# A change to a kernel

A Trainium2 kernel in Tile for eight cores. Each change is traced through the code before it is run; then its result is given, and at the end why.

## The reference

~~~python
import numpy as np
import jax
import jax.numpy as jnp
def _softmax(x, axis=-1):
    return jax.nn.softmax(x, axis=axis)
def _gelu(x):
    return jax.nn.gelu(x, approximate=True)
def _silu(x):
    return jax.nn.silu(x)
def _sigmoid(x):
    return jax.nn.sigmoid(x)
def _layernorm(x, axis=-1, eps=1e-05):
    m = jnp.mean(x, axis=axis, keepdims=True)
    v = jnp.var(x, axis=axis, keepdims=True)
    return (x - m) / jnp.sqrt(v + eps)
def _scatter_add(tgt, idx, src, axis=0):
    return tgt.at[idx].add(src)
def _segment_sum(src, seg, n):
    return jax.ops.segment_sum(src, seg, n)
kernel_name = 'mk_xattn_ffn_d1_seqx_r8_7d802f'
def setup_float32(seed: int=0):
    np.random.seed(seed)
    _w = jnp.asarray
    def _rec_inputs():
        import jax
        import jax.numpy as jnp
        _rk = jax.random.key(0)
        x = 7.22e-05 + 1 * jax.random.normal(jax.random.fold_in(_rk, 1), (8, 56, 128), jnp.float32)
        _lenS = 56 - jax.random.randint(jax.random.fold_in(_rk, 7), (8,), 0, max(1, 56 // 4) + 1, jnp.int32)
        _lenS2 = 1500 - jax.random.randint(jax.random.fold_in(_rk, 8), (8,), 0, max(1, 1500 // 4) + 1, jnp.int32)
        _ctx_768P = jax.random.normal(jax.random.fold_in(_rk, 11), (8, 16, 96), jnp.float32)
        _ctx_768c = jax.random.dirichlet(jax.random.fold_in(_rk, 511), 0.3 * jnp.ones((16,), jnp.float32), (8, 1500))
        _ctx_768t = jnp.einsum('bsk,bkd->bsd', _ctx_768c, _ctx_768P)
        _ctx_768t = _ctx_768t * jax.lax.rsqrt(jnp.mean(jnp.square(_ctx_768t)) + 1e-12) * 0.953939
        ctx_768 = 2.09791e-05 + 1.00001 * (_ctx_768t + 0.3 * jax.random.normal(jax.random.fold_in(_rk, 611), (8, 1500, 96), jnp.float32))
        return (x, ctx_768)
    x, ctx_768 = _rec_inputs()
    def _L0_xattn_setup():
        import jax, jax.numpy as jnp
        import numpy as np
        HEADS = 8
        DIM_HEAD = 64
        SCALE = DIM_HEAD ** (-0.5)
        key = jax.random.key(0)
        ks = jax.random.split(key, 7)
        b, n, m = (4, 256, 128)
        qd, cd, inner = (128, 96, HEADS * DIM_HEAD)
        s = lambda fan_in: 1.0 / np.sqrt(fan_in)
        return {'x': jax.random.normal(ks[0], (b, n, qd), jnp.float32), 'context': jax.random.normal(ks[1], (b, m, cd), jnp.float32), 'Wq': jax.random.normal(ks[2], (qd, inner), jnp.float32) * s(qd), 'Wk': jax.random.normal(ks[3], (cd, inner), jnp.float32) * s(cd), 'Wv': jax.random.normal(ks[4], (cd, inner), jnp.float32) * s(cd), 'Wout': jax.random.normal(ks[5], (inner, qd), jnp.float32) * s(inner), 'bout': jax.random.normal(ks[6], (qd,), jnp.float32) * 0.01}
    _L0_xattn_all = _L0_xattn_setup()
    _L0_xattn_in = {k: v for k, v in _L0_xattn_all.items() if k in ('Wq', 'Wk', 'Wv', 'Wout', 'bout')}
    del _L0_xattn_all
    def _L0_ffn_setup():
        import jax, jax.numpy as jnp
        import numpy as np
        QMAX = 127.0
        def _ste_round(v):
            return v + jax.lax.stop_gradient(jnp.round(v) - v)
        def _act_fake_quant(x, clip_factor):
            scale = jax.nn.sigmoid(clip_factor) * jnp.max(jnp.abs(x)) / QMAX
            return jnp.clip(_ste_round(x / scale), -QMAX - 1.0, QMAX) * scale
        def _weight_fake_quant(w):
            scale = jnp.max(jnp.abs(w), axis=1, keepdims=True) / QMAX
            return jnp.clip(_ste_round(w / scale), -QMAX - 1.0, QMAX) * scale
        key = jax.random.key(0)
        k1, k2, k3, k4 = jax.random.split(key, 4)
        B, S, H, I = (8, 1024, 128, 352)
        return {'x': jax.random.normal(k1, (B, S, H), dtype=jnp.float32), 'clip_x': jnp.full((1,), 4.0, dtype=jnp.float32), 'clip_down': jnp.full((1,), 4.0, dtype=jnp.float32), 'w_gate': jax.random.normal(k2, (I, H), dtype=jnp.float32) * 0.02, 'w_up': jax.random.normal(k3, (I, H), dtype=jnp.float32) * 0.02, 'w_down': jax.random.normal(k4, (H, I), dtype=jnp.float32) * 0.02}
    _L0_ffn_all = _L0_ffn_setup()
    _L0_ffn_in = {k: v for k, v in _L0_ffn_all.items() if k in ('clip_x', 'clip_down', 'w_gate', 'w_up', 'w_down')}
    del _L0_ffn_all
    return {'x': x, 'ctx_768': ctx_768, 'L0_xattn_Wq': _L0_xattn_in['Wq'], 'L0_xattn_Wk': _L0_xattn_in['Wk'], 'L0_xattn_Wv': _L0_xattn_in['Wv'], 'L0_xattn_Wout': _L0_xattn_in['Wout'], 'L0_xattn_bout': _L0_xattn_in['bout'], 'L0_ffn_clip_x': _L0_ffn_in['clip_x'], 'L0_ffn_clip_down': _L0_ffn_in['clip_down'], 'L0_ffn_w_gate': _L0_ffn_in['w_gate'], 'L0_ffn_w_up': _L0_ffn_in['w_up'], 'L0_ffn_w_down': _L0_ffn_in['w_down']}
def reference_float32(x, ctx_768, L0_xattn_Wq, L0_xattn_Wk, L0_xattn_Wv, L0_xattn_Wout, L0_xattn_bout, L0_ffn_clip_x, L0_ffn_clip_down, L0_ffn_w_gate, L0_ffn_w_up, L0_ffn_w_down):
    import jax
    import jax.numpy as jnp
    def _L0_xattn_ref(x, context, Wq, Wk, Wv, Wout, bout):
        import jax, jax.numpy as jnp
        import numpy as np
        HEADS = 8
        DIM_HEAD = 64
        SCALE = DIM_HEAD ** (-0.5)
        b, n, _ = x.shape
        m = context.shape[1]
        q = (x @ Wq).reshape(b, n, HEADS, DIM_HEAD)
        k = (context @ Wk).reshape(b, m, HEADS, DIM_HEAD)
        v = (context @ Wv).reshape(b, m, HEADS, DIM_HEAD)
        sim = jnp.einsum('bihd,bjhd->bhij', q, k) * SCALE
        attn = jax.nn.softmax(sim, axis=-1)
        out = jnp.einsum('bhij,bjhd->bihd', attn, v).reshape(b, n, HEADS * DIM_HEAD)
        return out @ Wout + bout
    def _L0_ffn_ref(x, clip_x, clip_down, w_gate, w_up, w_down):
        import jax, jax.numpy as jnp
        import numpy as np
        QMAX = 127.0
        def _ste_round(v):
            return v + jax.lax.stop_gradient(jnp.round(v) - v)
        def _act_fake_quant(x, clip_factor):
            scale = jax.nn.sigmoid(clip_factor) * jnp.max(jnp.abs(x)) / QMAX
            return jnp.clip(_ste_round(x / scale), -QMAX - 1.0, QMAX) * scale
        def _weight_fake_quant(w):
            scale = jnp.max(jnp.abs(w), axis=1, keepdims=True) / QMAX
            return jnp.clip(_ste_round(w / scale), -QMAX - 1.0, QMAX) * scale
        xq = _act_fake_quant(x, clip_x[0])
        gate = jnp.einsum('bsh,ih->bsi', xq, _weight_fake_quant(w_gate))
        up = jnp.einsum('bsh,ih->bsi', xq, _weight_fake_quant(w_up))
        h = _act_fake_quant(jax.nn.silu(gate) * up, clip_down[0])
        return jnp.einsum('bsi,hi->bsh', h, _weight_fake_quant(w_down))
    x = x + _L0_xattn_ref(_layernorm(x, axis=-1), ctx_768, L0_xattn_Wq, L0_xattn_Wk, L0_xattn_Wv, L0_xattn_Wout, L0_xattn_bout)
    x = x + _L0_ffn_ref(_layernorm(x, axis=-1), L0_ffn_clip_x, L0_ffn_clip_down, L0_ffn_w_gate, L0_ffn_w_up, L0_ffn_w_down)
    return x
_drawn_inputs = setup_float32
def setup_float32(seed=0):
    import zlib
    import numpy as np
    out = dict(_drawn_inputs(seed))
    spreads = {}
    factors = {'L0_xattn_bout': 5.997,
     'L0_ffn_w_gate': 5.712,
     'L0_ffn_w_up': 5.062,
     'L0_ffn_w_down': 5.111}
    for name, (base, spread) in spreads.items():
        noise = np.random.default_rng([zlib.crc32(name.encode()), seed]).standard_normal(out[name].shape)
        drawn = base * np.exp(spread * noise) if base else spread * noise
        out[name] = jnp.asarray(drawn.astype(out[name].dtype))
    for name, factor in factors.items():
        out[name] = (out[name] * factor).astype(out[name].dtype)
    return out
def setup_inputs():
    return {k: jnp.asarray(v).astype(jnp.bfloat16) for k, v in setup_float32(0).items()}
def reference(**inputs):
    out = reference_float32(**{k: v.astype(jnp.float32) for k, v in inputs.items()})
    return jax.tree.map(lambda v: v.astype(jnp.bfloat16), out)
~~~

## The kernel

This version passes the check below.

~~~python
import struct
from concourse import bass, mybir
from concourse.libnrt import PhysicalAddress, get_dma_mask_from_physical, logical_to_physical_core_id
F32 = mybir.dt.float32
BF = mybir.dt.bfloat16
FH = mybir.dt.float16
I32 = mybir.dt.int32
ALU = mybir.AluOpType
ACT = mybir.ActivationFunctionType
AX = mybir.AxisListType
ENG = mybir.EngineType
PSUM = bass.MemoryType.PSUM
N = 56
D = 128
CD = 96
H = 8
KP = 125
NJ = 12
EPS = 1e-5
HALF = 1536.0
HK = 700
TINY = 1e-18
CH = 112
ONES2 = struct.unpack("f", struct.pack("I", 0x3F803F80))[0]
SHIFT = 24.0
ZLO = 1.0
ZHI = 60000.0
CORES = 8
def input_shard_spec():
    batch = (("core_a", "core_b", "hbm"), None, None)
    return {"x": batch, "ctx_768": batch}
def kernel(tc, ins, outs):
    nc = tc.nc
    sb_cm = tc.tile_pool(name="sb", bufs=1)
    wk_cm = tc.tile_pool(name="wk", bufs=2)
    sim_cm = tc.tile_pool(name="ps_sim", bufs=4, space=PSUM)
    acc_cm = tc.tile_pool(name="ps_acc", bufs=2, space=PSUM)
    tp_cm = tc.tile_pool(name="ps_tp", bufs=2, space=PSUM)
    with sb_cm as sb, wk_cm as wk, sim_cm as ps_sim, acc_cm as ps_acc, tp_cm as ps_tp:
        kernel(nc, tc, ins, outs[0], sb, wk, ps_sim, ps_acc, ps_tp)
def kernel(nc, tc, ins, out, sb, wk, ps_sim, ps_acc, ps_tp):
    pe, act, dve, pool = nc.tensor, nc.scalar, nc.vector, nc.gpsimd
    def T(shape, dt, name):
        return sb.tile(shape, dt, name=name, tag=name)
    def PT(shape, dt, name):
        return ps_tp.tile(shape, dt, name=name, tag="tp")
    def PS(shape, dt, name):
        return ps_sim.tile(shape, dt, name=name, tag="sp")
    def PA(shape, dt, name):
        return ps_acc.tile(shape, dt, name=name, tag="acc")
    M1 = T([128, CORES, 1], F32, "M1")
    M2 = T([128, CORES, 1], F32, "M2")
    oall = T([N // 2, 7, 2, D], BF, "oall")
    warm = T([128, 128], BF, "warm")
    dve.memset(warm[:].bitcast(F32), 0.0)
    dve.memset(oall[:].rearrange("n b t d -> n (b t d)").bitcast(F32), 0.0)
    identf = T([128, 128], F32, "identf")
    pool.memset(identf[:], 1.0)
    pool.affine_select(out=identf[:], in_=identf[:], pattern=[[-1, 128]], compare_op=ALU.is_equal,
                       fill=0.0, base=0, channel_multiplier=1)
    x_sb = T([N, D], BF, "x_sb")
    xp = T([N, D], BF, "xp")
    wq = T([D, 512], BF, "wq")
    wkk = T([CD, 512], BF, "wkk")
    ctx = T([KP, NJ, CD], BF, "ctx")
    wv = T([CD, 512], BF, "wv")
    wo = T([128, 4, D], BF, "wo")
    w2 = T([128, 6, D], BF, "w2")
    wd = T([D, 352], BF, "wd")
    bb = T([N, D], BF, "bb")
    clips = T([128, 2], BF, "clips")
    with tc.collective(replica_groups=[list(range(CORES))], shared_outs=[M1[:], M2[:], oall[:]], sems=3) as cc, \
            tc.manual_schedule(engines={ENG.PE, ENG.Activation, ENG.DVE, ENG.Pool, ENG.SP}):
        nc.sync.dma_start(out=x_sb[:], in_=ins["x"][0])
        ctx_src = ins["ctx_768"][0].rearrange("(p j) d -> p j d", j=NJ)
        act.dma_start(out=wkk[:], in_=ins["L0_xattn_Wk"][:, :])
        nc.sync.dma_start(out=wq[:], in_=ins["L0_xattn_Wq"][:, :])
        nc.sync.dma_start(out=ctx[:, 0:4, :], in_=ctx_src[:, 0:4, :])
        nc.sync.dma_start(out=ctx[:, 4:12, :], in_=ctx_src[:, 4:12, :])
        nc.sync.dma_start(out=wv[:], in_=ins["L0_xattn_Wv"][:, :])
        nc.sync.dma_start(out=wo[:], in_=ins["L0_xattn_Wout"].rearrange("(c p) d -> p c d", p=128))
        for t in range(2):
            nc.sync.dma_start(out=xp[28 * t:28 * t + 28, :], in_=ins["x"][0].rearrange("(e t) d -> t e d", t=2)[t])
        for k, nm in enumerate(("L0_ffn_w_gate", "L0_ffn_w_up")):
            src = ins[nm][:, :]
            nc.sync.dma_start(out=w2[:, 3 * k:3 * k + 3, :],
                              in_=bass.AP(src.tensor, src.offset, [[D, 128], [CH * D, 3], [1, D]]))
        for lo in (0, 176):
            nc.sync.dma_start(out=wd[:, lo:lo + 176], in_=ins["L0_ffn_w_down"][:, lo:lo + 176])
        act.preload_act_table_set("natural_log_exp_and_others")
        epsc = T([N, 1], F32, "epsc")
        dve.memset(epsc[:], EPS)
        epsd = T([N, 1], F32, "epsd")
        dve.memset(epsd[:], EPS * D * D)
        ident = T([128, 128], BF, "ident")
        dve.tensor_copy(ident[:], identf[:])
        identh = T([128, 128], FH, "identh")
        dve.tensor_copy(identh[:], identf[:])
        ctxT = T([CD + 1, NJ * KP], BF, "ctxT")
        dve.memset(ctxT[CD:CD + 1, 0:HK].bitcast(F32), ONES2)
        qk = T([CD + 1, 8, N], FH, "qk")
        ones112 = T([112, 1], FH, "ones112")
        ctx1 = T([KP, NJ, 98], BF, "ctx1")
        pool.memset(qk[CD:CD + 1, :, :].rearrange("p h n -> p (h n)"), -SHIFT)
        pool.memset(ctx1[:, :, CD:98], 1.0)
        pool.dma_start(out=clips[:, 0:1], in_=ins["L0_ffn_clip_x"][:].partition_broadcast(128))
        pool.dma_start(out=clips[:, 1:2], in_=ins["L0_ffn_clip_down"][:].partition_broadcast(128))
        pool.dma_start(out=bb[:], in_=ins["L0_xattn_bout"][:].partition_broadcast(N))
        pool.memset(ones112[:], 1.0)
        def heat(n, pool_of=PT):
            wps = pool_of([128, 128], F32, "wps")
            for k in range(n):
                pe.matmul(wps[:], lhsT=warm[:], rhs=warm[:], start=True, stop=True)
        heat(23, PA)
        st = T([N, 6], F32, "st")
        dve.bn_stats(out=st[:], in_=x_sb[:])
        mv = T([N, 2], F32, "mv")
        dve.bn_aggr(out=mv[:], in_=st[:])
        lv = T([N, 1], F32, "lv")
        act.activation(out=lv[:], in_=mv[:, 1:2], func=ACT.Ln, bias=epsc[:])
        rs = T([N, 1], F32, "rs")
        act.activation(out=rs[:], in_=lv[:], func=ACT.Exp, scale=-0.5)
        xn = T([N, D], FH, "xn")
        dve.tensor_scalar(out=xn[:], in0=x_sb[:], scalar1=mv[:, 0:1], scalar2=None, op0=ALU.subtract)
        dve.memset(ctxT[CD:CD + 1, HK:].bitcast(F32), ONES2)
        rsd = T([N, N], FH, "rsd")
        dve.tensor_scalar(out=rsd[:], in0=identh[0:N, 0:N], scalar1=rs[:], scalar2=None, op0=ALU.mult)
        pwk = PT([128, 4, CD], BF, "pwk")
        for c in range(4):
            pe.transpose(pwk[:, c, :], wkk[:, 128 * c:128 * c + 128], ident[0:CD, 0:CD])
        wkT = T([128, 4, CD], BF, "wkT")
        act.copy(wkT[:], pwk[:])
        heat(3, PA)
        def ctx_group(g, pool_of):
            pc = pool_of([CD, 4, 128], BF, "pc%d" % g)
            for k in range(4):
                pe.transpose(pc[:, k, 0:KP], ctx[:, 4 * g + k, :], ident[0:KP, 0:KP])
            return pc
        def ctx_out(copy, g, pc):
            copy(ctxT[0:CD, 500 * g:500 * g + 500].rearrange("p (j n) -> p j n", j=4), pc[:, :, 0:KP])
        pxn = PT([D, N], F32, "pxn")
        pe.matmul(pxn[:], lhsT=xn[:], rhs=rsd[:], start=True, stop=True)
        xnT = T([D, N], FH, "xnT")
        dve.tensor_copy(xnT[:].rearrange("d (t e) -> d t e", t=2), pxn[:].rearrange("d (e t) -> d t e", t=2))
        pc0 = ctx_group(0, PS)
        pool.tensor_copy(ctx1[:, 0:4, 0:CD], ctx[:, 0:4, :])
        pool.tensor_copy(ctx1[:, 4:12, 0:CD], ctx[:, 4:12, :])
        qT = T([128, 4, N], FH, "qT")
        pq = [PT([128, 2, N], F32, "pq%d" % k) for k in range(2)]
        for c in range(4):
            pe.matmul(pq[c // 2][:, c % 2, :], lhsT=wq[:, 128 * c:128 * c + 128], rhs=xnT[:], start=True, stop=True)
        pc1 = ctx_group(1, PS)
        def keep_q(copy, s, k):
            rows = slice(64 * s, 64 * s + 64)
            copy(qT[rows, 2 * k:2 * k + 2], pq[k][rows])
        def fold_k(s, pqk):
            for c in range(4):
                pe.matmul(pqk[c], lhsT=wkT[64 * s:64 * s + 64, c, :], rhs=qT[64 * s:64 * s + 64, c, :],
                          start=True, stop=True)
        keep_q(dve.tensor_copy, 0, 0)
        keep_q(act.copy, 0, 1)
        keep_q(dve.tensor_copy, 1, 0)
        keep_q(dve.tensor_copy, 1, 1)
        ctx_out(act.copy, 0, pc0)
        pk = [PA([CD, 2, N], F32, "pk%d" % k) for k in range(2)]
        fold_k(0, [pk[c // 2][:, c % 2, :] for c in range(4)])
        dve.tensor_copy(qk[0:CD, 0:2, :], pk[0][:])
        act.copy(qk[0:CD, 2:4, :], pk[1][:])
        pwv = PT([128, 4, CD], BF, "pwv")
        for c in range(4):
            pe.transpose(pwv[:, c, :], wv[:, 128 * c:128 * c + 128], ident[0:CD, 0:CD])
        wvT = T([128, 4, CD], BF, "wvT")
        ctx_out(act.copy, 1, pc1)
        dve.tensor_copy(wvT[:], pwv[:])
        def sims(hf, i):
            sp = PS([KP, 448], F32, "sp")
            for k in range(2):
                j = 2 * i + k
                pe.matmul(sp[:, 224 * k:224 * k + 224], lhsT=ctxT[:, KP * j:KP * j + KP],
                          rhs=qk[:, 4 * hf:4 * hf + 4, :].rearrange("p c n -> p (c n)"), start=True, stop=True)
            pr = wk.tile([KP, 448], FH, name="pr", tag="pr", bufs=8)
            act.activation(out=pr[:], in_=sp[:], func=ACT.Exp, scale=0.125)
            return pr
        def accumulators(hf):
            if hf == 0:
                t = PA([112, 2, CD + 1], F32, "acc0")
                return [t[:, c, :] for c in range(2)]
            return [PA([112, CD + 1], F32, "acc10"), PT([112, CD + 1], F32, "acc11")]
        def pv(hf, acc, pr, i):
            for c in (1, 0):
                for k in range(2):
                    j = 2 * i + k
                    lo = 224 * k + 112 * c
                    pe.matmul(acc[c][:], lhsT=pr[:, lo:lo + 112], rhs=ctx1[:, j, 0:97],
                              start=(j == 0 and (c == 1 or hf == 1)), stop=(j == NJ - 1), skip_group_check=True)
        on = [[T([112, CD], FH, "on%d%d" % (k, c)) for c in range(2)] for k in range(2)]
        ot = [[T([CD, 112], FH, "ot%d%d" % (k, c)) for c in range(2)] for k in range(2)]
        rz = [[T([112, 1], F32, "rz%d%d" % (k, c)) for c in range(2)] for k in range(2)]
        zc = T([112, 4], F32, "zc")
        bad = T([112, 4], FH, "bad")
        def invert(acc, hf, c):
            h = 2 * hf + c
            dve.reciprocal(rz[hf][c][:], acc[c][:, CD:CD + 1])
            dve.tensor_scalar(out=zc[:, h:h + 1], in0=acc[c][:, CD:CD + 1], scalar1=ZHI, scalar2=None, op0=ALU.min)
        def scale_rows(acc, hf):
            for c in (1, 0):
                invert(acc, hf, c)
            if hf == 0:
                for c in (1, 0):
                    dve.tensor_tensor(out=on[hf][c][:], in0=acc[c][:, 0:CD], in1=rz[hf][c][:].to_broadcast([112, CD]),
                                      op=ALU.mult)
            else:
                act.activation(out=on[hf][1][:], in_=acc[1][:, 0:CD], func=ACT.Copy, scale=rz[hf][1][:])
                dve.tensor_tensor(out=on[hf][0][:], in0=acc[0][:, 0:CD], in1=rz[hf][0][:].to_broadcast([112, CD]),
                                  op=ALU.mult)
            for c in (1, 0):
                h = 2 * hf + c
                dve.scalar_tensor_tensor(out=bad[:, h:h + 1], in0=zc[:, h:h + 1], scalar=ZLO, in1=acc[c][:, CD:CD + 1],
                                         op0=ALU.max, op1=ALU.not_equal)
        def flip(hf, c):
            pot = PS([CD, 112], FH, "pot%d%d" % (hf, c))
            pe.transpose(pot[:], on[hf][c][:], identh[0:112, 0:112])
            return pot
        wvo = [T([CD, 4, D], FH, "wvo%d" % k) for k in range(2)]
        def fold_o(s):
            pw = (PA if s == 0 else PT)([CD, 4, D], F32, "pw%d" % s)
            for c in range(4):
                pe.matmul(pw[:, c, :], lhsT=wvT[64 * s:64 * s + 64, c, :], rhs=wo[64 * s:64 * s + 64, c, :],
                          start=True, stop=True)
            dve.tensor_copy(wvo[s][:], pw[:])
        def project(py, hf, c, start=False, stop=False):
            for s in range(2):
                pe.matmul(py[:], lhsT=ot[hf][c][:, N * s:N * s + N], rhs=wvo[hf][:, 2 * c + s, :],
                          start=(start and s == 0), stop=(stop and s == 1))
        xb = T([N, D], F32, "xb")
        x1 = T([N, D], F32, "x1")
        xs = T([N, 1], F32, "xs")
        xcf = T([N, D + 2], F32, "xc")
        pool.memset(xcf[:, D:D + 2], TINY)
        xc = xcf[:, 0:D]
        sq = T([N, D], F32, "sq")
        ss = T([N, 1], F32, "ss")
        lv2 = T([N, 1], F32, "lv2")
        rs2 = T([N, 1], F32, "rs2")
        sd2 = T([N, 1], F32, "sd2")
        rmr = T([N, 1], F32, "rmr")
        rm0 = T([N, 1], F32, "rm0")
        rm1 = T([N, 1], F32, "rm1")
        def residual_ln(py):
            dve.scalar_tensor_tensor(out=x1[:], in0=py[:], scalar=1.0, in1=xb[:], op0=ALU.mult, op1=ALU.add,
                                     accum_out=xs[:])
            act.activation(out=sq[:], in_=x1[:], func=ACT.Square, bias=xs[:], scale=-float(D), accum_out=ss[:])
            dve.tensor_scalar(out=xc, in0=x1[:], scalar1=float(D), scalar2=xs[:], op0=ALU.mult, op1=ALU.subtract)
            act.activation(out=lv2[:], in_=ss[:], func=ACT.Ln, bias=epsd[:], scale=1.0 / D)
            dve.tensor_reduce(out=rm0[:], in_=xcf[:], axis=AX.X, op=ALU.max, apply_absolute_value=True)
            dve.reciprocal(rmr[:], rm0[:])
            act.activation(out=sd2[:], in_=lv2[:], func=ACT.Exp, scale=0.5)
            act.activation(out=rs2[:], in_=lv2[:], func=ACT.Exp, scale=-0.5)
        amax = T([128, 6], F32, "amax")
        wsc = T([128, 6], F32, "wsc")
        winv = T([128, 6], F32, "winv")
        w2q = T([128, 6, D], FH, "w2q")
        w2d = T([128, 6, D], FH, "w2d")
        w2T = [T([D, 3, 128], FH, "w2T%d" % k) for k in range(2)]
        chalf = T([128, N], FH, "chalf")
        pool.memset(chalf[:], -HALF)
        def gu_max():
            dve.tensor_reduce(out=amax[:], in_=w2[:], axis=AX.X, op=ALU.max, apply_absolute_value=True)
        def gu_scale():
            dve.tensor_scalar(out=wsc[:], in0=amax[:], scalar1=1.0 / 127.0, scalar2=None, op0=ALU.mult)
            dve.reciprocal(winv[:], wsc[:])
        def gu_quant(c):
            pool.tensor_scalar(out=w2q[:, c, :], in0=w2[:, c, :], scalar1=winv[:, c:c + 1], scalar2=HALF,
                              op0=ALU.mult, op1=ALU.add)
        def gu_dequant(c):
            pool.tensor_scalar(out=w2d[:, c, :], in0=w2q[:, c, :], scalar1=-HALF, scalar2=wsc[:, c:c + 1],
                              op0=ALU.add, op1=ALU.mult)
        dmax = T([D, 1], F32, "dmax")
        dsc = T([D, 1], F32, "dsc")
        dinv = T([D, 1], F32, "dinv")
        dt_ = T([D, 352], FH, "dt_")
        wdq = T([D, 352], FH, "wdq")
        wdT = T([128, 3, D], FH, "wdT")
        ce = T([128, 2], F32, "ce")
        ce1 = T([128, 2], F32, "ce1")
        sg = T([128, 2], F32, "sg")
        idsc = T([128, 2, 128], F32, "idsc")
        def d_max():
            dve.tensor_reduce(out=dmax[:], in_=wd[:], axis=AX.X, op=ALU.max, apply_absolute_value=True)
        def d_scale():
            dve.tensor_scalar(out=dsc[:], in0=dmax[:], scalar1=1.0 / 127.0, scalar2=None, op0=ALU.mult)
            dve.reciprocal(dinv[:], dsc[:])
        def d_quant():
            pool.tensor_scalar(out=dt_[:], in0=wd[:], scalar1=dinv[:], scalar2=HALF, op0=ALU.mult, op1=ALU.add)
            pool.tensor_scalar(out=wdq[:], in0=dt_[:], scalar1=-HALF, scalar2=dsc[:], op0=ALU.add, op1=ALU.mult)
        pool.tensor_tensor(out=xb[:], in0=xp[:], in1=bb[:], op=ALU.add)
        acc0 = accumulators(0)
        pr = [None] * 12
        def S(i):
            pr[i] = sims(i // 6, i % 6)
        def PV(i):
            pv(i // 6, acc0 if i < 6 else acc1, pr[i], i % 6)
        S(0)
        S(1)
        pc2 = ctx_group(2, PT)
        ctx_out(dve.tensor_copy, 2, pc2)
        S(2)
        S(3)
        pk1 = PT([CD, 4, N], F32, "pk")
        fold_k(1, [pk1[:, c, :] for c in range(4)])
        dve.tensor_copy(qk[0:CD, 4:8, :], pk1[:])
        fold_o(0)
        fold_o(1)
        gu_max()
        gu_scale()
        d_max()
        d_scale()
        for c in range(6):
            gu_quant(c)
        for i in range(6):
            S(i + 4)
            PV(i)
        scale_rows(acc0, 0)
        acc1 = accumulators(1)
        S(10)
        PV(6)
        S(11)
        PV(7)
        PV(8)
        PV(9)
        PV(10)
        PV(11)
        scale_rows(acc1, 1)
        act.activation(out=ce[:], in_=clips[:], func=ACT.Exp, scale=-1.0)
        pool.tensor_scalar(out=ce1[:], in0=ce[:], scalar1=1.0, scalar2=127.0, op0=ALU.add, op1=ALU.mult)
        for c in range(6):
            gu_dequant(c)
        po0 = [flip(0, c) for c in range(2)]
        for c in range(2):
            act.copy(ot[0][c][:], po0[c][:])
        py = PA([N, D], F32, "py")
        po11 = flip(1, 1)
        po10 = flip(1, 0)
        pbad = PT([1, 4], F32, "pbad")
        pe.matmul(pbad[:], lhsT=ones112[:], rhs=bad[:], start=True, stop=True)
        flag = T([1, 1], I32, "flag")
        project(py, 0, 0, start=True)
        project(py, 0, 1)
        act.copy(ot[1][1][:], po11[:])
        dve.tensor_copy(ot[1][0][:], po10[:])
        dve.tensor_reduce(out=flag[:], in_=pbad[:], axis=AX.X, op=ALU.max)
        project(py, 1, 1)
        project(py, 1, 0, stop=True)
        dve.reciprocal(sg[:], ce1[:])
        for k in range(2):
            pool.tensor_scalar(out=idsc[:, k, :], in0=identf[:], scalar1=(ce1, sg)[k][:, k:k + 1], scalar2=1.0,
                              op0=ALU.mult, op1=ALU.mult)
            if k == 0:
                d_quant()
        unsafe = nc.values_load(flag[0:1, 0:1], engines=[ENG.PE, ENG.Activation, ENG.DVE])
        heat(17)
        residual_ln(py)
        with tc.If(unsafe > 0, preferred_fallthrough_block=False):
            mx2 = T([112, 4, 3], F32, "mx2")
            mx = T([112, 4], F32, "mx")
            mrow = T([112, 4, CD + 1], FH, "mrow")
            dve.memset(mrow[:], 0.0)
            for c in range(4):
                for k in range(3):
                    ma = PS([112, 500], F32, "ma")
                    pe.matmul(ma[:], lhsT=qk[0:CD, 2 * c:2 * c + 2, :].rearrange("p h n -> p (h n)"),
                              rhs=ctxT[0:CD, 500 * k:500 * k + 500], start=True, stop=True)
                    dve.tensor_reduce(out=mx2[:, c, k:k + 1], in_=ma[:], axis=AX.X, op=ALU.max)
            dve.tensor_reduce(out=mx[:], in_=mx2[:], axis=AX.X, op=ALU.max)
            dve.tensor_scalar(out=mrow[:, :, CD], in0=mx[:], scalar1=-1.0, scalar2=None, op0=ALU.mult)
            pmr = PT([CD + 1, 4, 112], FH, "pmr")
            for c in range(4):
                pe.transpose(pmr[:, c, :], mrow[:, c, :], identh[0:112, 0:112])
            dve.tensor_copy(qk[CD:CD + 1, :, :].rearrange("p h n -> p (h n)"),
                            pmr[CD:CD + 1, :, :].rearrange("p c n -> p (c n)"))
            for hf in range(2):
                accb = accumulators(hf)
                for i in range(6):
                    pv(hf, accb, sims(hf, i), i)
                scale_rows(accb, hf)
                for c in range(2):
                    dve.tensor_copy(ot[hf][c][:], flip(hf, c)[:])
            pyb = PA([N, D], F32, "pyb")
            for k in range(4):
                project(pyb, k // 2, k % 2, k == 0, k == 3)
            residual_ln(pyb)
        dve.tensor_tensor(out=rm1[:], in0=rmr[:], in1=sd2[:], op=ALU.mult)
        heat(1)
        def broadcast(rm, P, op, name, M, k):
            prm = PT([128, P], F32, name + "p")
            pe.matmul(prm[:], lhsT=rm[:].to_broadcast([P, 128]), rhs=idsc[0:P, k, 0:P], start=True, stop=True)
            mine = T([128, 1], F32, name)
            dve.tensor_reduce(out=mine[:], in_=prm[:], axis=AX.X, op=op)
            return cc.remote_dma_broadcast_einops(M[:], mine[:], remote_sem=cc.sems[k], repeat="R p c -> S p R c")
        def chip(name, M, k, inc, op):
            cc.wait_inc(cc.sems[k], inc, acquire=[M[:]])
            r = T([128, 1], F32, name + "r")
            dve.tensor_reduce(out=r[:], in_=M[:], axis=AX.XY, op=op)
            return r
        def inverse(r, name):
            t = T([128, 1], F32, name)
            dve.reciprocal(t[:], r[:])
            return t
        def quant(dst, src, inv, shape, name):
            t = T(shape, F32, name + "t")
            dve.tensor_scalar(out=t[:], in0=src, scalar1=inv[:], scalar2=127.0, op0=ALU.mult, op1=ALU.min)
            dve.tensor_scalar(out=dst, in0=t[:], scalar1=-128.0, scalar2=HALF, op0=ALU.max, op1=ALU.add)
        x2 = T([N, D], F32, "x2")
        dve.tensor_scalar(out=x2[:], in0=xc, scalar1=rs2[:], scalar2=None, op0=ALU.mult)
        inc1 = broadcast(rm1, N, ALU.min, "m1", M1, 0)
        px2 = PT([D, N], F32, "px2")
        pe.transpose(px2[:], x2[:], identf[0:N, 0:N])
        act.preload_act_table_set("silu_and_others")
        x2T = T([D, N], F32, "x2T")
        act.copy(x2T[:], px2[:])
        for k, copy in enumerate((dve.tensor_copy, act.copy)):
            pw2 = PS([D, 3, 128], FH, "pw2%d" % k)
            for c in range(3):
                pe.transpose(pw2[:, c, :], w2d[:, 3 * k + c, :], identh[:])
            copy(w2T[k][:], pw2[:])
        pwd = PT([128, 3, D], FH, "pwd")
        for c, lo in enumerate((0, CH, 2 * CH)):
            pe.transpose(pwd[:, c, :], wdq[:, lo:lo + 128], identh[:])
        act.copy(wdT[:], pwd[:])
        pool.memset(wdT[0:128 - CH, 1:3, :], 0.0)
        heat(6, PS)
        pgu = [PS([128, 3, N], F32, "pg"), PS([128, 3, N], F32, "pu")]
        for k in range(2):
            for c in range(3):
                pe.matmul(pgu[k][:, c, :], lhsT=w2T[k][:, c, :], rhs=chalf[:], start=(c == 0), stop=False,
                          skip_group_check=True)
        heat(6, PS)
        inv1 = chip("a", M1, 0, inc1, ALU.min)
        xq = T([D, N], FH, "xq")
        quant(xq[:], x2T[:], inv1, [D, N], "qa")
        sx = inverse(inv1, "sx")
        for k in range(2):
            for c in range(3):
                pe.matmul(pgu[k][:, c, :], lhsT=w2T[k][:, c, :], rhs=xq[:], start=False, stop=(c == 2),
                          skip_group_check=True)
        sl = T([128, 3, N], F32, "sl")
        hh = T([128, 3, N], F32, "hh")
        act.activation(out=sl[:], in_=pgu[0][:], func=ACT.Silu, scale=sx[:])
        dve.tensor_tensor(out=hh[:], in0=pgu[1][:], in1=sl[:], op=ALU.mult)
        po = PT([N, D], F32, "po")
        for c in range(3):
            pe.matmul(po[:], lhsT=chalf[:], rhs=wdT[:, c, :], start=(c == 0), stop=False, skip_group_check=True)
        heat(12, PA)
        rmh = T([128, 1], F32, "rmh")
        dve.tensor_reduce(out=rmh[:], in_=hh[:], axis=AX.XY, op=ALU.max, apply_absolute_value=True)
        inc2 = broadcast(rmh, 128, ALU.max, "m2", M2, 1)
        heat(14, PA)
        sh = chip("b", M2, 1, inc2, ALU.max)
        inv2 = inverse(sh, "inv2")
        hq = T([128, 3, N], FH, "hq")
        hc = T([128, 3, N], F32, "hc")
        dve.tensor_scalar(out=hc[:], in0=hh[:], scalar1=inv2[:], scalar2=127.0, op0=ALU.mult, op1=ALU.min)
        for c in range(3):
            dve.tensor_scalar(out=hq[:, c, :], in0=hc[:, c, :], scalar1=-128.0, scalar2=HALF, op0=ALU.max, op1=ALU.add)
            pe.matmul(po[:], lhsT=hq[:, c, :], rhs=wdT[:, c, :], start=False, stop=(c == 2), skip_group_check=True)
        shx = T([128, 1], F32, "shx")
        dve.tensor_tensor(out=shx[:], in0=sh[:], in1=sx[:], op=ALU.mult)
        fin = T([N, D], BF, "fin")
        dve.scalar_tensor_tensor(out=fin[:], in0=po[:], scalar=shx[0:N, :], in1=x1[:], op0=ALU.mult, op1=ALU.add)
        for arm in tc.SwitchCoreId([ENG.Pool], n=512):
            rank = arm.logical % CORES
            base = arm.logical - rank
            def phys(r):
                return logical_to_physical_core_id((base + r) % 128, arm.node_id_4 & 1, trn_type="TRN2")
            root = phys(0)
            if rank == 0:
                total = sum(bin(get_dma_mask_from_physical(phys(r), root)).count("1") for r in range(1, CORES)) * 2
                cc.wait_inc(cc.sems[2], total, acquire=[oall[:]])
            else:
                for t in range(2):
                    cc.remote_dma(oall[:, rank - 1, t, :], fin[28 * t:28 * t + 28, :], remote_sem=cc.sems[2],
                                  pid=PhysicalAddress.from_phys(root).pnc, routing_id=arm.pa.rid,
                                  dma_engine_mask=get_dma_mask_from_physical(arm.pa.phys, root))
    for t, eng in enumerate((nc.sync, nc.scalar)):
        eng.dma_start(out=out[0].rearrange("(e t) d -> t e d", t=2)[t], in_=fin[28 * t:28 * t + 28, :])
    nc.sync.dma_start(out=out[1:8].rearrange("b (n t) d -> n b t d", t=2), in_=oall[:])
~~~

## The check

Each version is built for the chip and then run in the instruction-level simulator with its race detector on. The run must end, and the outputs must be finite and agree with the reference within bounds. A version can fail by a data race, a semaphore race, a deadlock, NaN or inf, wrong values, a read of memory that it has not written, or a refusal by the build. The simulator fills memory that was never written with NaN and refuses most reads of bytes that still belong to an earlier tile. Tile gives a tile its slot at its first write; tiles of one tag take their slots in the order in which the code first writes them, while other ready work may be reordered; a deadlock over slots is found when the kernel is built.

## Change 1, to the kernel above

~~~diff
--- before.py
+++ after.py
@@ -120,10 +120,10 @@
         act.activation(out=lv[:], in_=mv[:, 1:2], func=ACT.Ln, bias=epsc[:])
         rs = T([N, 1], F32, "rs")
         act.activation(out=rs[:], in_=lv[:], func=ACT.Exp, scale=-0.5)
-        xn = T([N, D], FH, "xn")
+        xn = T([N, D], BF, "xn")
         dve.tensor_scalar(out=xn[:], in0=x_sb[:], scalar1=mv[:, 0:1], scalar2=None, op0=ALU.subtract)
         dve.memset(ctxT[CD:CD + 1, HK:].bitcast(F32), ONES2)
-        rsd = T([N, N], FH, "rsd")
+        rsd = T([N, N], BF, "rsd")
         dve.tensor_scalar(out=rsd[:], in0=identh[0:N, 0:N], scalar1=rs[:], scalar2=None, op0=ALU.mult)
         pwk = PT([128, 4, CD], BF, "pwk")
         for c in range(4):
@@ -140,7 +140,7 @@
             copy(ctxT[0:CD, 500 * g:500 * g + 500].rearrange("p (j n) -> p j n", j=4), pc[:, :, 0:KP])
         pxn = PT([D, N], F32, "pxn")
         pe.matmul(pxn[:], lhsT=xn[:], rhs=rsd[:], start=True, stop=True)
-        xnT = T([D, N], FH, "xnT")
+        xnT = T([D, N], BF, "xnT")
         dve.tensor_copy(xnT[:].rearrange("d (t e) -> d t e", t=2), pxn[:].rearrange("d (e t) -> d t e", t=2))
         pc0 = ctx_group(0, PS)
         pool.tensor_copy(ctx1[:, 0:4, 0:CD], ctx[:, 0:4, :])
~~~

### Trace

1. Diff, hunk by hunk.
- Hunk 1a: `xn = T([N, D], BF, "xn")`, FH to BF. A [56,128] SBUF tile, tag `xn`, bufs=1. Written by a DVE `tensor_scalar` subtract.
- Hunk 1b: `rsd = T([N, N], BF, "rsd")`, FH to BF. A [56,56] SBUF tile, tag `rsd`.
- Hunk 2: `xnT = T([D, N], BF, "xnT")`, FH to BF. A [128,56] SBUF tile, tag `xnT`.
- No instruction, wait, semaphore, PSUM tag, index or order is altered.

2. Space. Both types take two bytes: `xn` stays 256 bytes per partition, `rsd` 112 and `xnT` 112. No pool grows and no slot order changes.

3. Who touches these tiles?
- `xn` is written by `dve.tensor_scalar(out=xn[:], in0=x_sb[:], scalar1=mv[:, 0:1] ...)` and read only as `lhsT=xn[:]` of the `pxn` matmul.
- `rsd` is written from `identh[0:N, 0:N]` times `rs[:]` and read only as `rhs=rsd[:]` there.
- `xnT` is written by the copy out of `pxn` and read only as `rhs=xnT[:]` of the four `pq` matmuls.
- Each write covers the whole tile. `xnT` through "d (t e) -> d t e" with t=2 names 2*28=56 columns, so nothing is left unwritten.
- Every access is the same as before, and Tile derives the cross-engine waits from it. No new pair of accesses is left unordered.

4. Are the `pxn` operands legal? `pe.matmul(pxn[:], lhsT=xn[:], rhs=rsd[:], start=True, stop=True)` now has bf16 on both sides, K=56, M=128, N=56, into an F32 tile. This is a plain bf16 matmul with float32 PSUM output. It is a matmul, not a `pe.transpose`, so no output type has to follow the input. A type left behind on one side would have been the suspicion; both sides changed together.

5. Are the `pq` operands legal? `lhsT=wq[:, 128*c:128*c+128]` is BF and `rhs=xnT[:]` is now BF. At c=0 the output is `pq[0][:, 0, :]`, at c=1 `pq[0][:, 1, :]`, at c=3 `pq[1][:, 1, :]`, each 56 fp32 columns. The pair, formerly bf16 with fp16, is now uniform.

6. DVE operands. `identh` FH times `rs` F32 into BF is a 16-bit write with fp32 compute inside. The Trainium skill's Vector page says operands are converted on load, so fp16 in and bf16 out is an ordinary cast. Could a low-precision check object? These outputs are elementwise, with no reduction and no `accum_out`, so nothing accumulates into bf16. The PSUM read of `pxn` stays F32 and the narrow side lies in SBUF.

7. Downstream types: `qT`, `qk`, `pr`, `on` and `ot` keep FH, so `fold_k`, `sims`, `flip` and the `If` body see unchanged types. Neither that body nor the residual path reads `xn` or `xnT`.

8. Precision, the real effect. bf16 has an 8-bit significand, so rounding is at most 2^-9, about 0.2%, against 2^-12 before. Three roundings enter: x minus mean, rs (one factor for a whole row), and xnT. Their combined rms is about 0.2 to 0.3%. Does that spoil the scores? q and k entries are of order 1, so the scaled scores have a spread of order 1 and the error is about 0.004. Softmax weights move by about 0.4%, partly cancelled by normalisation and by averaging over keys. The attention output, of size about 0.4 after `Wout`, moves by about 0.001.

9. Does int8 rounding amplify this? x1 takes `xb`, which comes from `xp` and `bb`, so the residual stays exact to float32. A move of 0.001 against a step of about 4.5/127=0.035 flips around 3% of the `xq` codes by one step, giving an rms near 0.006. In `hh` some further codes flip by one step. The output moves by a few percent of its spread at most. The fp16 version already flips some codes, and flip noise grows with the square root of the input error, so the rise over it is perhaps two times. The check's bound is not printed, so this stays the one open risk.

10. Range and the guard. bf16 has more range than fp16, so no overflow arises. Z is a sum over 1500 keys of exp(s-3), around 100, well between `ZLO` 1 and `ZHI` 60000; a 0.4% shift does not set `flag`. Were it set, the `If` body would recompute from `qk` anyway.

11. Weighing. No race, space or operand fault was found. The riskiest change is the bf16 `xnT` feeding `pq`; its legality is closed by `wq` being BF, and its error is damped because `residual_ln` adds the unrounded `xb`. The forecast is a pass, with wrong values as the alternative if the bound is tight.

Verdict before the run: it passes the check (chance of passing: 82 in 100).

### Result

The version gave wrong values.

~~~text
AssertionError: relative error 2.604169e-02 > 2e-2
assert 0.026041686963142616 < 0.02
~~~

## Trying a fix

Steps 8 and 9 located this: the bf16 roundings of `xn`, `rsd` and `xnT` move int8 codes, and 2.604169e-02 exceeds the 2e-2 bound that step 9 left open. A repair must supply the rounded-off parts; bf16 remainders in the same accumulations restore them and keep all three tiles bf16.

~~~diff
--- before.py
+++ after.py
@@ -123,7 +123,13 @@
         xn = T([N, D], BF, "xn")
         dve.tensor_scalar(out=xn[:], in0=x_sb[:], scalar1=mv[:, 0:1], scalar2=None, op0=ALU.subtract)
+        xnl = T([N, D], BF, "xnl")
+        dve.scalar_tensor_tensor(out=xnl[:], in0=x_sb[:], scalar=mv[:, 0:1], in1=xn[:],
+                                 op0=ALU.subtract, op1=ALU.subtract)
         dve.memset(ctxT[CD:CD + 1, HK:].bitcast(F32), ONES2)
         rsd = T([N, N], BF, "rsd")
         dve.tensor_scalar(out=rsd[:], in0=identh[0:N, 0:N], scalar1=rs[:], scalar2=None, op0=ALU.mult)
+        rsl = T([N, N], BF, "rsl")
+        dve.scalar_tensor_tensor(out=rsl[:], in0=identh[0:N, 0:N], scalar=rs[:], in1=rsd[:],
+                                 op0=ALU.mult, op1=ALU.subtract)
         pwk = PT([128, 4, CD], BF, "pwk")
         for c in range(4):
@@ -140,7 +146,13 @@
             copy(ctxT[0:CD, 500 * g:500 * g + 500].rearrange("p (j n) -> p j n", j=4), pc[:, :, 0:KP])
         pxn = PT([D, N], F32, "pxn")
-        pe.matmul(pxn[:], lhsT=xn[:], rhs=rsd[:], start=True, stop=True)
+        pe.matmul(pxn[:], lhsT=xn[:], rhs=rsd[:], start=True, stop=False)
+        pe.matmul(pxn[:], lhsT=xnl[:], rhs=rsd[:], start=False, stop=False)
+        pe.matmul(pxn[:], lhsT=xn[:], rhs=rsl[:], start=False, stop=True)
         xnT = T([D, N], BF, "xnT")
         dve.tensor_copy(xnT[:].rearrange("d (t e) -> d t e", t=2), pxn[:].rearrange("d (e t) -> d t e", t=2))
+        xnTl = T([D, N], BF, "xnTl")
+        dve.tensor_tensor(out=xnTl[:].rearrange("d (t e) -> d t e", t=2),
+                          in0=pxn[:].rearrange("d (e t) -> d t e", t=2),
+                          in1=xnT[:].rearrange("d (t e) -> d t e", t=2), op=ALU.subtract)
         pc0 = ctx_group(0, PS)
         pool.tensor_copy(ctx1[:, 0:4, 0:CD], ctx[:, 0:4, :])
@@ -149,5 +161,6 @@
         pq = [PT([128, 2, N], F32, "pq%d" % k) for k in range(2)]
         for c in range(4):
-            pe.matmul(pq[c // 2][:, c % 2, :], lhsT=wq[:, 128 * c:128 * c + 128], rhs=xnT[:], start=True, stop=True)
+            pe.matmul(pq[c // 2][:, c % 2, :], lhsT=wq[:, 128 * c:128 * c + 128], rhs=xnT[:], start=True, stop=False)
+            pe.matmul(pq[c // 2][:, c % 2, :], lhsT=wq[:, 128 * c:128 * c + 128], rhs=xnTl[:], start=False, stop=True)
         pc1 = ctx_group(1, PS)
         def keep_q(copy, s, k):
~~~

Each bf16 value now has a bf16 remainder, so the normalised input carries about 16 significant bits, more than the fp16 original; the dropped product `xnl` by `rsl` is about 2^-18. Three small SBUF tiles add 512 bytes per partition, padding included, and no PSUM slot. Each accumulation group closes before the next one starts in its bank. The remaining risk is chance code flips, whose fp16 baseline error is not printed. Chance of passing: 88 in 100.

The patched version passed the check.

The run confirms that rounding in `xn`, `rsd` and `xnT` caused the wrong values; it does not show how much each tile or remainder contributes, and the patched version was not run on a chip. The patch cures the fault. It adds six matmuls, three DVE instructions and a wait of the `pq` groups for `xnTl`. Untried: `FH` in `xn` and `rsd`, with a remainder for `xnT` alone. "about 2^-18" is too low as a bound: each remainder reaches 2^-8 of its value, so the product reaches 2^-16. "A repair must supply the rounded-off parts" holds only if the tiles stay bf16: the kernel with `FH` in all three passes too.

## Why change 1 failed

The deciding rule is the format's: bf16 keeps 8 significant bits and fp16 keeps 11, so each stored value is rounded eight times more coarsely. Before the change `FH` in the three tiles protected these lines. The limit comes from the check. That flips in `quant` and shifts of the shared scales do the amplifying is likely, not computed. A chip would store the same bf16 tiles, so accuracy is harmed there too.

The trace in hindsight. Step 9 went wrong. It concluded that "The output moves by a few percent of its spread at most" and the forecast still stayed at a pass. A few percent is on the wrong side of a 2% bound. The trace noted that the bound was not printed, but did not weigh its own figure against any plausible one.

Its "perhaps two times" is not shown false: the ratio of eight holds for the three tiles alone and gives about 2.8 under the square root, and the unchanged fp16 roundings in `qT`, `qk`, `pr`, `on` and `ot` lower it. Step 9 never sized the FFN term, although the `factors` lines print the enlarged weights, and it ignored the shift of the shared scales through `rm1` and `rmh`.

Step 8 misstated the roundings: half a unit is up to 2^-8 for bf16 and 2^-11 for fp16, not 2^-9 and 2^-12. Step 11's "damped because `residual_ln` adds the unrounded `xb`" goes too far: the sum keeps the residual exact, but it leaves the whole attention error in `x1`, from which the codes are made. Steps 4 and 5 hold, and the patched version passes with the same bf16 operand pairs. Wrong values were named as the alternative, so the cause was partly reached.

To carry over. When fp16 intermediates become bf16 ahead of a rounding to int8 codes, carry the eightfold coarser error through the quantisers to the output's relative error. Where the bound may be as low as 2%, an estimate of a few percent is evidence against a pass, even with every operand legal.
